# A change to a kernel

A Trainium2 kernel in raw Bass. Each change is traced through the code before it is run; then its result is given, and at the end why.

## The inputs

From the reference program:

~~~python
kernel_name = 'mk_pixart_seq_d4_seqx_r8_c75a26'
~~~

The reference program's inputs, by name, type and shape:

~~~text
x: float32 [16, 256, 128]
ctx_1024: float32 [16, 1601, 128]
cond_1024: float32 [16, 128]
L0_xcond_Wq: float32 [128, 128]
L0_xcond_bq: float32 [128]
L0_xcond_Wkv: float32 [128, 256]
L0_xcond_bkv: float32 [256]
L0_xcond_Wp: float32 [128, 128]
L0_xcond_bp: float32 [128]
L0_xcond_Wss_q: float32 [128, 256]
L0_xcond_bss_q: float32 [256]
L0_xcond_Wss_kv: float32 [128, 256]
L0_xcond_bss_kv: float32 [256]
L1_xcond_adaln_w: float32 [128, 768]
L1_xcond_adaln_b: float32 [768]
L1_xcond_qkv_w: float32 [128, 384]
L1_xcond_qkv_b: float32 [384]
L1_xcond_sa_proj_w: float32 [128, 128]
L1_xcond_sa_proj_b: float32 [128]
L1_xcond_q_w: float32 [128, 128]
L1_xcond_q_b: float32 [128]
L1_xcond_kv_w: float32 [128, 256]
L1_xcond_kv_b: float32 [256]
L1_xcond_ca_proj_w: float32 [128, 128]
L1_xcond_ca_proj_b: float32 [128]
L1_xcond_fc1_w: float32 [128, 512]
L1_xcond_fc1_b: float32 [512]
L1_xcond_fc2_w: float32 [512, 128]
L1_xcond_fc2_b: float32 [128]
L2_xcond_W_mod: float32 [128, 768]
L2_xcond_b_mod: float32 [768]
L2_xcond_W_qkv: float32 [128, 384]
L2_xcond_b_qkv: float32 [384]
L2_xcond_W_proj: float32 [128, 128]
L2_xcond_b_proj: float32 [128]
L2_xcond_W_qc: float32 [128, 128]
L2_xcond_b_qc: float32 [128]
L2_xcond_W_kvc: float32 [128, 256]
L2_xcond_b_kvc: float32 [256]
L2_xcond_W_cproj: float32 [128, 128]
L2_xcond_b_cproj: float32 [128]
L2_xcond_W_mlp1: float32 [128, 512]
L2_xcond_b_mlp1: float32 [512]
L2_xcond_W_mlp2: float32 [512, 128]
L2_xcond_b_mlp2: float32 [128]
L3_xcond_ln_gamma: float32 [128]
L3_xcond_ln_beta: float32 [128]
L3_xcond_Wq: float32 [128, 128]
L3_xcond_Wk: float32 [128, 128]
L3_xcond_Wv: float32 [128, 128]
L3_xcond_router_W: float32 [384, 3]
L3_xcond_router_b: float32 [3]
L3_xcond_e_w1: float32 [3, 384, 256]
L3_xcond_e_b1: float32 [3, 256]
L3_xcond_e_w2: float32 [3, 256, 128]
L3_xcond_e_b2: float32 [3, 128]
L3_xcond_gate_w1: float32 [384, 128]
L3_xcond_gate_b1: float32 [128]
L3_xcond_gate_w2: float32 [128, 128]
L3_xcond_gate_b2: float32 [128]
L3_xcond_out_w: float32 [128, 128]
L3_xcond_out_b: float32 [128]
~~~

## The kernel

This version passes the check below. Parts that the changes do not touch are left out, as marked.

~~~python
import numpy as np
import concourse.bass as bass
from concourse import mybir
from contextlib import ExitStack
B, N, D = 16, 256, 128
S = 1601
H, HD = 16, 8
EARLY = 3
G = 4
NG = H // G
NPAIR = NG // 2
STEP = 16
R9 = 9 * HD
MR = 96
NR = 16
# ... lines 16 to 19 left out
FULL = S // 128
LAST = S - FULL * 128
LN_EXP = "natural_log_exp_and_others"
CHUNKS = [(0, 401), (401, 400), (801, 400), (1201, 400)]
SPANS = [(0, 401), (400, 401), (800, 401), (1200, 401)]
CROSS_TILES = [128] * FULL + [LAST]
SELF_TILES = [128, 128]
M_L0 = dict(scq=0, shq=1, sck=2, shk=3)
M_L1 = dict(sh_a=4, sc_a=5, g_a=6, sh_m=7, sc_m=8, g_m=9)
M_L2 = dict(sh_a=10, sc_a=11, g_a=12, sh_m=13, sc_m=14, g_m=15)
NMOD = 16
MOD_SCALES = (0, 2, 5, 8, 11, 14)
# ... lines 32 to 39 stand in the diff
    main = [("mean", D), ("pick", 2 * G), ("ident", D), ("eps5", 1), ("eps6", 1), ("one", 1)]
    for a in ATT:
        main += [(a + "wq", D), (a + "wk", D), (a + "wv", D), (a + "wp", NPAIR * D), (a + "bv", NPAIR),
                 (a + "bq", 1), (a + "bk", 1), (a + "bp", 1)]
    for m in MLP:
# ... lines 45 to 58 left out
class Count:
    def __init__(self, start, per, batches):
        self.start, self.per, self.batches = dict(start), per, batches
    def at(self, name, b, k):
        return self.start.get(name, 0) + b * self.per[name] + k
    def after(self):
        return {n: self.start.get(n, 0) + self.batches * p for n, p in self.per.items()}
class Phase:
    def __init__(self, name, start, before):
        self.name, self.before = name, before
        self.cross = name in ("a0", "c1", "c2")
        self.raw = name == "c1"
        self.tiles = CROSS_TILES if self.cross else SELF_TILES
        self.nt = len(self.tiles)
        self.nk = sum(self.tiles)
        self.eps = "eps5" if name == "a0" else "eps6"
        self.mod = {"a0": (0, 1), "s1": (5, 4), "s2": (11, 10)}.get(name)
# ... lines 76 to 78 left out
        self.nm = G * len(SPANS) if self.cross else G // 2
        ctx = self.cross and not self.raw
        if self.cross:
            self.prep = ["mean", "square", "var", "norm", "q"]
            if ctx:
# ... lines 84 to 97 stand in the diff
            ctx_rstd=1 if ctx else 0, ctx_offset=1 if ctx else 0, ctx_normed=1 if ctx else 0,
            split_stored=16 + 16 * len(self.key_stores), stream_done=1 if self.gate is not None else 0,
            **{"packed_loaded%d" % g: 112 if self.cross else 64 for g in range(NG)}), B)
        self.shift_tile = self.nt - 2 if self.cross else self.nt - 1
    def after(self):
        return self.c.after()
    def maximum_at(self, slot):
        t, n = slot
        spread = max(n - 2, 1)
        return [j for j in range(self.nm) if min(j * spread // self.nm, n - 1) == t]
    def early(self, first, end):
# ... lines 109 to 115 stand in the diff
                at.update(v1=36, v2=40, v3=42)
# ... lines 117 to 123 stand in the diff
                          k0=4, k1=4, k2=5, k3=5, v0=6, v1=6, v2=7, v3=7)
        return [(at[n], "prep", n) for n in sorted(self.prep, key=lambda n: at[n])]
def head_rows():
    cross, own = [(h, h * S, (h + 1) * S) for h in range(1, G)], [(h, h * N, (h + 1) * N) for h in range(G)]
    return [[(2 * h + 2, c0, c1, 1.0) for h, c0, c1 in cross] + [(2, G * N, S, 1.0)] +
# ... lines 129 to 131 left out
class Element:
    def __init__(self, ph, b, prev, nxt, misc):
        self.ph, self.b, self.prev, self.nxt, self.misc = ph, b, prev, nxt, misc
        pieces = []
        if ph is None:
            if nxt:
                pieces += [(0, "prep", n) for n in nxt[0].prep]
            if prev:
                pieces += [(0, "post", n) for n in ("d", "e", "y")]
        else:
            if prev:
                at = dict(d=3, e=5, y=9) if ph.cross else dict(d=1, e=3, y=4)
                pieces += [(at[n], "post", n) for n in at]
            if nxt:
# ... lines 146 to 152 stand in the diff
    def group(self, g):
        return (self.ph, self.b, g) if g < NG else (*self.nxt, g - NG) if self.nxt else None
    def maxima(self, g, t):
        ahead, far, nt = self.group(g + 1), self.group(g + 2), self.ph.nt
        if not self.ph.cross or not ahead or not ahead[0].cross:
            return [(*ahead, j) for j in ahead[0].maximum_at((t, nt))] if ahead else []
        if t >= nt - EARLY:
            p = t - (nt - EARLY)
            return [(*far, j) for j in far[0].early(p, p + 1)] if far and far[0].cross else []
        return [(*ahead, j) for j in ahead[0].early(t + EARLY, t + EARLY + 1)]
    def maxima_behind(self, g, t):
        if self.ph.cross or g < NG - 1 or t < self.ph.nt - 1 or not self.nxt or not self.nxt[0].cross:
            return []
        return [(*self.nxt, 1, j) for j in self.nxt[0].early(0, EARLY)]
    def owner(self, role):
        return {"post": self.prev, "prep": self.nxt}[role]
    def use(self, role, name):
        return self.misc + self.uses.index((role, name))
    def here(self, slot):
        found = [(r, n) for s, r, n in self.pieces if s == slot]
        if found and found[0] in [("rows", "r%d" % g) for g in range(NG)]:
            return [], found
        return found[:1], found[1:]
def elements(ph, misc, chained, follows):
    last = B - 1
    out = {}
    out["before"] = None if chained else Element(None, None, None, (ph, 0), misc)
    misc += 0 if chained else len(out["before"].uses)
    out["first"] = Element(ph, 0, (chained, last) if chained else None, (ph, 1), misc)
    misc += len(out["first"].uses)
# ... lines 183 to 193 left out
        self.mod, self.gate = ((8, 7), 9) if name == "m1" else ((14, 13), 15)
# ... lines 195 to 199 left out
class LastPhase:
    def __init__(self, start):
# ... lines 202 to 207 left out
        nt = len(CROSS_TILES)
        one.update(l_max=2 * len(CHUNKS), l_maxed=2 * len(CHUNKS), l_scores=nt, l_probs=nt, l_pv=nt, l_acc=nt, l_pb=2,
                   l_pbc=2)
        self.c = Count({}, one, B)
        two = dict.fromkeys("""l_biases l_g2 l_tanh l_gate l_out l_delta l_stream""".split(), 1)
        two.update(l_hidden=7, l_silu=7, l_expert=3, l_w=3, l_routed=3)
        self.c2 = Count({}, two, B // 2)
        self.tail = dict(sum=1, spread=3, ev=5, logits=7, pb0=10, pb1=12)
        self.maxima = {4 + j: j for j in range(2 * len(CHUNKS))}
    def run(self, engine, loop, step, experts):
        step(0, 0, False, True)
        step(1, 1, True, True)
        with loop(engine, 1, B // 2 - 1) as i:
            step(i * 2, 0, True, True)
            experts(i + -1)
            step(i * 2 + 1, 1, True, True, i + -1)
        step(B - 2, 0, True, True)
        experts(B // 2 - 2)
        step(B - 1, 1, True, False, B // 2 - 2)
def build(nc, xT, ctxN, ctxT, wmod, wmain, w3, outT, phases):
# ... lines 228 to 230 left out
    start = dict(probs_full=3, pv_done=2, heads_copied=2)
# ... lines 232 to 234 left out
    for name in phases:
        before = plan[-1] if plan and isinstance(plan[-1], Phase) else None
        plan.append(Phase(name, start, before) if name in ATT else
                    MlpPhase(name, start) if name in MLP else LastPhase(start))
        if name != "l3":
            start = {**start, **plan[-1].after()}
    misc = 0
    for k, ph in enumerate(plan):
        if isinstance(ph, Phase):
# ... lines 244 to 263 stand in the diff
        return full_at.get((ph.before.name, B - 1, NG - 1)) if ph.before else None
    stream_total = {k: (ph.misc_after, ph.after().get("stream_done", 0) if not isinstance(ph, LastPhase) else 0)
                    for k, ph in enumerate(plan)}
    ctx = ExitStack()
    with ctx:
        def sb(name, shape, dt):
            return ctx.enter_context(nc.sbuf_tensor(name, shape, dt))
        sems = {}
        def sem(name):
            if name not in sems:
                sems[name] = ctx.enter_context(nc.semaphore(name))
            return sems[name]
        def wait(eng, name, n):
            if not (isinstance(n, int) and n <= 0):
                eng.wait_ge(sem(name), n)
# ... lines 279 to 281 left out
        KP = [sb("KP%d" % g, [128, G * S], bf16) for g in range(NG)]
        QP = [sb("QP%d" % g, [128, G * N], bf16) for g in range(NG)]
# ... lines 284 to 288 left out
        KSF = sb("KSF", [D, 3 * S + 1], bf16)
        KS = KSF[:, 0:3 * S].rearrange("p (r k) -> p r k", r=3)
        QS = sb("QS", [D, 3, N], bf16)
        REST = sb("REST", [D, N + S], f32)
# ... lines 293 to 318 left out
        MP = [ctx.enter_context(nc.psum_tensor("pair%d" % k, [128, 1024], f32)) for k in range(2)]
        OB, MISC = [ctx.enter_context(nc.psum_tensor("bank%d" % k, [128, 512], f32)) for k in (6, 7)]
        bank = SC + [MP[k][:, c:c + 512] for k in range(2) for c in (0, 512)] + [OB, MISC]
# ... lines 322 to 334 left out
        def wait_apart(eng, name, n):
            eng.wait_ge(sem(name), n)
            eng.sem_inc(sem("passed"), 1)
        def stream_ready(eng, ph):
            if ph is not None:
                wait(eng, "misc_free", ph.misc_after)
                wait(eng, "stream_done", ph.after().get("stream_done", 0))
        def before(ph):
# ... lines 343 to 380 left out
        def mlp_tensor(pe, ph):
            at = ph.c.at
            stream_ready(pe, before(ph))
            def mean(u):
                if u >= 2:
                    pe.wait_ge(sem("mlp_centered"), at("mlp_centered", u - 2, 1))
                nc.tensor.matmul(bank[u % 2][:, :], w("mean"), unit(X, u), start=True, stop=True).then_inc(
                    sem("mlp_mean"), 1)
            def var(u):
# ... lines 390 to 392 left out
                nc.tensor.matmul(bank[2 + u % 2][:, :], w("mean"), SQU[u % SETS], start=True, stop=True).then_inc(
# ... lines 394 to 413 left out
        def mlp_scalar(act, ph):
            at = ph.c.at
            def square(u):
# ... lines 417 to 438 left out
        def mlp_vector(dve, ph):
            at = ph.c.at
            def center(u):
# ... lines 442 to 444 left out
                nc.vector.tensor_tensor(XCU[u % SETS], unit(X, u), bank[u % 2][:, :], ALU.subtract).then_inc(
                    sem("mlp_centered"), 1)
            def norm(u):
# ... lines 448 to 476 left out
        def last_sync(sp, ph):
            at, at2 = ph.c.at, ph.c2.at
            def load(b, r):
                sp.dma_start(CTX_T[r][:, 0:S], ctxT[ds(b, 1)].rearrange("o d s -> (o d) s")).then_inc(
# ... lines 481 to 485 left out
            def store(i):
                sp.wait_ge(sem("l_stream"), at2("l_stream", i, 1))
                sp.dma_start(outT[:, ds(i * 2 * N, 2 * N)], X[:, ds(i * 2 * N, 2 * N)]).then_inc(
# ... lines 489 to 493 left out
            for r in range(2):
                sp.wait_ge(sem("l_pv"), at("l_pv", r, len(CROSS_TILES)))
                load(2 + r, r)
            with loop(sp, 1, B // 2 - 1) as i:
                for r in range(2):
                    sp.wait_ge(sem("l_pv"), at("l_pv", i * 2 + r, len(CROSS_TILES)))
# ... lines 500 to 503 left out
            sp.wait_ge(sem("out_stored"), 16 * (B // 2))
        def last_tensor(pe, ph):
# ... lines 506 to 517 left out
            def mean(u):
                if u >= 2:
                    pe.wait_ge(sem("l_centered"), at0("l_centered", u - 2, 1))
                nc.tensor.matmul(bank[u % 2][:, :], w("mean"), unit(X, u), start=True, stop=True).then_inc(
                    sem("l_mean"), 1)
            def project(u, name, need, free, first, lhsT, rhs):
# ... lines 524 to 526 left out
                nc.tensor.matmul(bank[first + u % 2][:, :], lhsT, rhs, start=True, stop=True).then_inc(sem(name), 1)
# ... lines 528 to 537 left out
            def maximum(b, r, j):
                if j == 0:
                    pe.wait_ge(sem("l_query"), at("l_query", b, 1))
                    pe.wait_ge(sem("l_ctxT%d" % r), (b - r) * 8 + 16)
                    wait(pe, "l_rowed", at("l_rowed", b, 0))
                else:
                    wait(pe, "l_maxed", at("l_maxed", b, j - len(MB) + 1))
# ... lines 545 to 547 left out
            def rows(b, r):
# ... lines 549 to 553 left out
            def tail(b, r, t):
                if t == ph.tail["sum"]:
                    pe.wait_ge(sem("l_acc"), at("l_acc", b, len(CROSS_TILES)))
                    wait(pe, "l_pbc", at("l_pbc", b, 0))
# ... lines 558 to 593 left out
            def step(b, r, prev, ahead, done=None):
                kn, kT = CTX_N[r], CTX_T[r]
                if done is not None:
                    pe.wait_ge(sem("l_w"), at2("l_w", done, 3))
                for t in range(len(CROSS_TILES) + 1):
# ... lines 599 to 601 left out
                    if t < len(CROSS_TILES):
                        kt, v = CROSS_TILES[t], r * len(CROSS_TILES) + t
                        wait(pe, "l_probs", at("l_probs", b, t - 1))
# ... lines 605 to 608 left out
                    if t:
                        kt, v = CROSS_TILES[t - 1], r * len(CROSS_TILES) + t - 1
                        if t == 1:
                            wait(pe, "l_heads", at("l_heads", b, 0))
# ... lines 613 to 617 left out
                    if ahead and t in ph.maxima:
                        if done is not None and ph.maxima[t] == 0:
                            pe.wait_ge(sem("l_tanh"), at2("l_tanh", done, 1))
                        if done is not None and ph.maxima[t] == 1:
                            pe.wait_ge(sem("l_delta"), at2("l_delta", done, 1))
# ... lines 623 to 656 left out
        def last_scalar(act, ph):
# ... lines 658 to 678 left out
            def tail(b, r, t):
                half = slice(r * N, (r + 1) * N)
# ... lines 681 to 689 left out
            def step(b, r, prev, ahead, done=None):
                for t, kt in enumerate(CROSS_TILES):
                    v = r * len(CROSS_TILES) + t
                    wait(act, "l_pv", at("l_pv", b, t - 1))
                    wait(act, "l_acc", at("l_acc", b, t - 1))
# ... lines 695 to 698 left out
                wait(act, "l_weighed", at("l_weighed", b, 0))
# ... lines 700 to 721 left out
        def last_vector(dve, ph):
# ... lines 723 to 739 left out
            def norms():
                for u in range(B // 2 + 4):
                    if u < B // 2:
# ... lines 743 to 745 left out
                        nc.vector.tensor_tensor(XCU[u % SETS], unit(X, u), bank[u % 2][:, :], ALU.subtract).then_inc(
# ... lines 747 to 765 left out
            def maximum(b, r, j):
                qt, c = j // len(CHUNKS), j % len(CHUNKS)
                after_b(b, "l_max", j + 1)
                nc.vector.tensor_reduce(MX[:, qt, c:c + 1], MB[j % 3][:, 0:CHUNKS[c][1]], AX.X, ALU.max).then_inc(
                    sem("l_maxed"), 1)
            def shifts(b, r):
# ... lines 772 to 777 left out
                nc.vector.tensor_tensor(NMB[r][:, 0:2, 1], NMF[:, 0:2], NMB[r][:, 0:2, 0], ALU.subtract).then_inc(
                    sem("l_shift_low"), 1)
            def tail(b, r, t):
# ... lines 781 to 790 left out
                elif t == ph.tail["logits"]:
# ... lines 792 to 800 left out
                    nc.vector.tensor_tensor(LT[:, 1, :].rearrange("p (t e) -> p t e", e=E3),
                                            LT[:, 0, :].rearrange("p (t e) -> p t e", e=E3),
                                            LT[:, 3, 0:2].unsqueeze(2).to_broadcast([128, 2, E3]),
                                            ALU.subtract).then_inc(sem("l_lsub"), 1)
# ... lines 805 to 815 left out
            def step(b, r, prev, ahead, done=None):
# ... lines 817 to 873 left out
        def _(sp):
            sp.dma_start(WM[:, :], wmod).then_inc(sem("wmod_loaded"), 16)
            first = COLS["s1wq"][0]
            sp.dma_start(W[:, 0:first], wmain[:, 0:first]).then_inc(sem("weights_loaded"), 16)
            sp.dma_start(X[:, 0:2 * N], xT[:, 0:2 * N]).then_inc(sem("x_loaded"), 16)
            def load_context(el, used):
                ph, b = el.nxt
                wait(sp, "misc_full", used)
                if ph.raw:
                    sp.dma_start(CT[:, 0:S], ctxT[ds(b, 1)].rearrange("o d s -> (o d) s")).then_inc(
                        sem("ctx_loaded"), 16)
                else:
                    sp.dma_start(CN[:, 0:FULL, :], ctxN[ds(b, 1), 0:FULL * 128, :].rearrange(
                        "o (p t) d -> (o p) t d", t=FULL)).then_inc(sem("ctx_loaded"), 16)
                    sp.dma_start(CN[0:LAST, FULL, :], ctxN[ds(b, 1), FULL * 128:S, :].rearrange(
                        "o p d -> (o p) d")).then_inc(sem("ctx_loaded"), 16)
            prepared = []
            def prepare(el, then=None):
                ph, b = el.nxt
                at = ph.c.at
                prepared.append(el)
                if ph.cross and (len(prepared) == 1 or not prepared[-2].nxt[0].cross):
                    load_context(el, el.misc)
                if el is plan[0].el["before"]:
                    sp.dma_start(X[:, 2 * N:B * N], xT[:, 2 * N:B * N]).then_inc(sem("rest_loaded"), 16)
                    sp.dma_start(W[:, first:NW], wmain[:, first:NW]).then_inc(sem("rest_loaded"), 16)
                for g in range(NG):
                    wait(sp, "packed_loaded%d" % g, at("packed_loaded%d" % g, b, 0))
                sp.wait_ge(sem("low_done"), at("low_done", b, 1))
# ... lines 903 to 909 stand in the diff
                for g in range(NG):
                    if then and then.nxt[0] is ph and g == (NG - 1 if ph.raw else NG - 2):
                        load_context(then, el.use("prep", "v3" if ph.raw else "t3") + 1)
                    if el.ph is None:
                        sp.wait_ge(sem("packs_set"), 2)
                        stream_ready(sp, before(ph))
                    else:
                        sp.wait_ge(sem("scores_full"), el.ph.c.at("scores_full", el.b, 2 * el.ph.nt * (g + 1)))
                    heads = 1 if ph.cross else G
                    for h in range(0, G, heads):
                        sp.dma_start(KP[g][0:R9, h * ph.nk:(h + heads) * ph.nk],
                                     kscr[:, G * g + h:G * g + h + heads, :].rearrange("r h k -> r (h k)").unsqueeze(
                                         1).to_broadcast([3 * HD, 3, heads * ph.nk])).then_inc(
                            sem("packed_loaded%d" % g), 16)
                    for r in range(3):
                        sp.dma_start(QP[g][24 * r:24 * r + 24, :],
                                     scr_q[:, :, G * g:G * g + G, :].rearrange("a d h q -> d a (h q)")).then_inc(
                            sem("packed_loaded%d" % g), 16)
            sp.wait_ge(sem("cleared"), 1)
            every = []
            for ph in plan:
                if isinstance(ph, Phase):
                    every += [ph.el["before"]] if ph.el["before"] else []
                    every += [ph.el["first"]] + [ph.el["middle"](i) for i in range(1, B - 1)]
                    every += [ph.el["last"]] if ph.el["last"].nxt else []
            for ph in plan:
                if isinstance(ph, Phase):
                    for el in every:
                        if el.ph is ph or el is ph.el["before"]:
                            k = every.index(el)
                            then = every[k + 1] if k + 1 < len(every) else None
                            prepare(el, then if then and then.nxt[0].cross else None)
                    if ph.name == "c2" and "l3" in phases:
                        stream_ready(sp, ph)
                        sp.dma_start(W3A, w3[:, 0:SPLIT3]).then_inc(sem("last_weights"), 16)
                        sp.dma_start(W3B, w3[:, SPLIT3:NW3]).then_inc(sem("last_weights"), 16)
                elif isinstance(ph, LastPhase):
                    last_sync(sp, ph)
            if not isinstance(plan[-1], LastPhase):
                stream_ready(sp, plan[-1])
                sp.dma_start(outT, X[:, :]).then_inc(sem("out_stored"), 16)
                sp.wait_ge(sem("out_stored"), 16)
        @block.tensor
        def _(pe):
# ... lines 954 to 969 left out
            def row_products(ph, g, out):
                c = 8 if ph.cross else 0
                for qt in range(2):
                    last = nc.tensor.matmul(out[MR:MR + NR, qt * 128:(qt + 1) * 128], NMB[g % 2][:, qt, c:c + NR],
                                            IDB[:, :], start=True, stop=True)
                return last
            def piece(el, role, name, cols=128):
                if name in NO_BANK:
                    return
                use = el.use(role, name)
                wait(pe, "misc_free", use)
                if role == "rows":
                    ph, b, g = el.group(int(name[1]) + 1)
                    pe.wait_ge(sem("shift_ready"), ph.c.at("shift_ready", b, g + 1))
                    row_products(ph, g, MISC).then_inc(sem("misc_full"), 1)
# ... lines 985 to 987 left out
                if name == "mean":
                    if ph.before and ph.before.gate is not None:
                        pe.wait_ge(sem("stream_done"), ph.before.c.at("stream_done", b, 1))
                    last = strips_of(cols, MISC[:, 0:N], w("mean"), xcols(b))
                elif name == "var":
                    pe.wait_ge(sem("squared"), at("squared", b, 1))
                    last = strips_of(cols, MISC[:, 0:N], w("mean"), SQ[:, 0:N])
                elif name == "q":
                    done = "normed" if ph.mod else "unit_done"
                    pe.wait_ge(sem(done), at(done, b, 1))
# ... lines 998 to 1000 left out
                elif name[0] == "t":
                    j = int(name[1])
                    pe.wait_ge(sem("ctx_normed"), at("ctx_normed", b, 1))
                    for k, t in enumerate(range(4 * j, min(4 * j + 4, ph.nt))):
                        last = nc.tensor.transpose(MISC[:, k * 128:(k + 1) * 128], CN[:, t, :], w("ident"))
                elif name[0] == "k":
                    c0, n = CHUNKS[int(name[1])]
# ... lines 1008 to 1010 left out
                elif name[0] == "v":
                    src = CT if ph.cross else XM
                    for k, t in enumerate(range(4 * int(name[1]), min(4 * int(name[1]) + 4, ph.nt))):
                        kt = ph.tiles[t]
                        last = strips_of(cols, MISC[0:kt, k * D:(k + 1) * D], src[:, t * 128:t * 128 + kt], w(ph.name + "wv"))
                elif name == "d":
# ... lines 1017 to 1019 left out
                elif name == "e":
# ... lines 1021 to 1023 left out
                elif name == "y":
                    for p in range(NPAIR):
                        last = strips_of(cols, MISC[:, 0:N], w(ph.name + "wp", p * D, D), ON[:, p * N:(p + 1) * N],
                                         start=(p == 0), stop=(p == NPAIR - 1))
                last.then_inc(sem("misc_full"), 1)
# ... lines 1029 to 1035 stand in the diff
                    c0 = h * ph.nk + t * 128
                    last = strips_of(cols, SC[half][0:kt, k * N:(k + 1) * N], KP[g][:, c0:c0 + kt],
                                     QP[g][:, h * N:(h + 1) * N])
                last.then_inc(sem("scores_full"), 1)
            def maximum(ph, b, g, j, cols=128):
                at = ph.c.at
# ... lines 1042 to 1048 stand in the diff
                        h, qt, (c0, n) = j // 4, j // 2 % 2, SPANS[j % 2 * 2 + k]
                        last = strips_of(cols, MP[j % 2][:, k * 512:k * 512 + n],
                                         QP[g][0:MR, h * N + qt * 128:h * N + qt * 128 + 128],
                                         KP[g][0:MR, h * ph.nk + c0:h * ph.nk + c0 + n])
                    else:
                        h = 2 * j + k
                        for qt in range(2):
                            last = strips_of(cols, MP[j % 2][:, (2 * qt + k) * N:(2 * qt + k + 1) * N],
                                             QP[g][0:MR, h * N + qt * 128:h * N + qt * 128 + 128],
                                             KP[g][0:MR, h * ph.nk:(h + 1) * ph.nk])
                last.then_inc(sem("max_full"), 1)
            def shift_rows(ph, b, g):
                pe.wait_ge(sem("shift_ready"), ph.c.at("shift_ready", b, g + 1))
                row_products(ph, g, MP[1]).then_inc(sem("rows_full"), 1)
            def head_values(ph, b, g, t):
                at, kt = ph.c.at, ph.tiles[t]
                if t == 0:
                    pe.wait_ge(sem("values_packed"), at("values_packed", b, g + 1))
                    if g % 2 == 0:
                        pe.wait_ge(sem("heads_copied"), at("heads_copied", b, g // 2))
                pe.wait_ge(sem("probs_full"), at("probs_full", b, 2 * (g * ph.nt + t + 1)))
                for h in range(G):
                    last = nc.tensor.matmul(OB[32 * h:32 * h + STEP + HD + 1, 0:N], VA[g % 2][0:kt, t, h, :],
                                            P[(g * ph.nt + t) % 2][0:kt, h * N:(h + 1) * N],
                                            start=(g % 2 == 0 and t == 0), stop=(g % 2 == 1 and t == ph.nt - 1))
                last.then_inc(sem("pv_done"), 1)
            def element(el):
                ph, b = el.ph, el.b
                last_tile = (el.prev[0], el.prev[1], NG - 1, el.prev[0].nt - 1) if el.prev else None
                for g in range(NG):
                    ahead = el.group(g + 1)
                    for t in range(ph.nt):
# ... lines 1081 to 1089 stand in the diff
                        for piece_ in among:
                            piece(el, *piece_, first if piece_[1] in SHORT else 128)
                        scores(ph, b, g, t, 1, first)
                        for j in js[third:2 * third]:
                            maximum(*j, first)
# ... lines 1095 to 1097 left out
                        for j in js[2 * third:]:
                            maximum(*j, then)
                        if ahead and not ph.cross and t == ph.shift_tile:
                            shift_rows(*ahead)
                        for piece_ in behind:
                            piece(el, *piece_, then if piece_[1] in SHORT else 128)
                        for j in el.maxima_behind(g, t):
                            maximum(*j)
            for ph in plan:
                if isinstance(ph, Phase):
                    if ph.el["before"]:
                        stream_ready(pe, before(ph))
                        for piece_ in sum(ph.el["before"].here(0), []):
                            piece(ph.el["before"], *piece_)
                        pe.wait_ge(sem("packs_set"), 2)
# ... lines 1113 to 1139 left out
        def _(act):
# ... lines 1141 to 1145 left out
            def piece(el, role, name):
                if role == "rows":
                    return
                ph, b = el.owner(role)
                at = ph.c.at
                use = None if name in NO_BANK else el.use(role, name)
                if name == "square":
                    act.wait_ge(sem("misc_free"), el.use(role, "mean") + 1)
                    nc.scalar.activation(SQ[:, 0:N], XC[:, 0:N], ACT.Square).then_inc(sem("squared"), 1)
                elif name == "var":
                    act.wait_ge(sem("misc_full"), use + 1)
                    nc.scalar.activation(LG[:, 0:N], MISC[:, 0:N], ACT.Ln, bias=w(ph.eps)).then_inc(sem("misc_free"), 1)
                    act.wait_ge(sem("misc_free"), use + 1)
                    nc.scalar.activation(RSTD[:, 0:N], LG[:, 0:N], ACT.Exp, scale=-0.5).then_inc(sem("rstd_done"), 1)
                elif name == "ctx_scale":
                    if ph.name == "a0":
                        act.wait_ge(sem("stats_done"), at("stats_done", b, 1))
                    nc.scalar.activation(CL[:, :], MV[:, b, :, 1], ACT.Ln, bias=w(ph.eps)).then_inc(sem("ctx_log"), 1)
                    act.wait_ge(sem("ctx_log"), at("ctx_log", b, 1))
                    nc.scalar.activation(CR[:, :], CL[:, :], ACT.Exp, scale=-0.5).then_inc(sem("ctx_rstd"), 1)
                elif name == "q" or name[0] == "k":
# ... lines 1167 to 1172 stand in the diff
                    else:
                        c0, n = CHUNKS[int(name[1])]
                        units = [("bk", 0, N + c0, n)]
                    for bias, c, r, n in units:
                        last = nc.scalar.activation(REST[:, r:r + n], MISC[:, c:c + n], ACT.Identity,
                                                    bias=w(ph.name + bias))
                    last.then_inc(sem("misc_free"), 1)
                elif name[0] == "t":
                    j = int(name[1])
                    n = 128 * min(4, ph.nt - 4 * j)
                    act.wait_ge(sem("misc_full"), use + 1)
# ... lines 1184 to 1186 left out
                    else:
                        last = nc.scalar.copy(CT[:, 512 * j:512 * j + n], MISC[:, 0:n])
                    last.then_inc(sem("misc_free"), 1)
                elif name[0] == "v":
                    j = int(name[1])
                    t0, n = 4 * j, min(4, ph.nt - 4 * j)
                    kt = ph.tiles[t0]
                    act.wait_ge(sem("misc_full"), use + 1)
                    if j == 0:
                        wait(act, "values_packed", at("values_packed", b, 0))
# ... lines 1197 to 1202 stand in the diff
                if half == 0:
                    act.wait_ge(sem("pv_done"), at("pv_done", b, v - 1))
                nc.scalar.activation(P[v % 2][0:kt, half * 2 * N:(half + 1) * 2 * N], SC[half][0:kt, :], ACT.Exp,
                                     scale=SCALE).then_inc(sem("probs_full"), 1)
            def copy_heads(ph, b, p):
                act.wait_ge(sem("pv_done"), ph.c.at("pv_done", b, (2 * p + 2) * ph.nt))
                nc.scalar.copy(RS[:, p * N:(p + 1) * N], OB[:, 0:N]).then_inc(sem("heads_copied"), 1)
            def element(el):
                ph, b = el.ph, el.b
                for g in range(NG):
                    for t in range(ph.nt):
                        among, behind = el.here(g * ph.nt + t)
                        exponentials(ph, b, g, t, 0)
                        for piece_ in among:
                            piece(el, *piece_)
                        exponentials(ph, b, g, t, 1)
                        if t == 0 and g == 2:
                            if el.prev:
                                act.wait_ge(sem("misc_free"), el.use("post", "e") + 1)
# ... lines 1222 to 1227 stand in the diff
                if isinstance(ph, Phase):
# ... lines 1229 to 1234 stand in the diff
                    element(ph.el["last"])
                    if ph.el["after"]:
                        copy_heads(ph, B - 1, 1)
                elif isinstance(ph, MlpPhase):
                    mlp_scalar(act, ph)
# ... lines 1240 to 1242 left out
        def _(dve):
# ... lines 1244 to 1264 left out
            for k, step in enumerate(head_rows()):
                dve.wait_ge(sem("keys_cleared"), k + 1)
                for g in range(2):
                    for rows, c0, c1, value in step:
                        last = nc.vector.memset(KP[g][MR:MR + rows, c0:c1], value)
                last.then_inc(sem("keys_cleared"), 1)
            dve.wait_ge(sem("keys_cleared"), 4)
            dve.sem_inc(sem("packs_set"), 1)
# ... lines 1273 to 1275 left out
            nc.vector.tensor_tensor(MODT[:, :].rearrange("p (k b) -> p k b", b=B),
                                    MISC[:, 0:NMOD * B].rearrange("p (k b) -> p k b", b=B),
                                    WM[:, NMOD * D:NMOD * (D + 1)].unsqueeze(2).to_broadcast([D, NMOD, B]),
# ... lines 1279 to 1282 left out
            last.then_inc(sem("mod_done"), 1)
            dve.wait_ge(sem("mod_done"), 1)
            dve.wait_ge(sem("x_loaded"), 16)
            def spread_rows(g):
                nc.vector.tensor_copy(QP[g][MR:MR + NR, N:G * N].rearrange("p (h q) -> p h q", q=N),
# ... lines 1288 to 1298 stand in the diff
                    dve.wait_ge(sem("misc_full"), use + 1)
                    nc.vector.tensor_copy(QP[g][MR:MR + NR, 0:N], MISC[MR:MR + NR, 0:N]).then_inc(sem("misc_free"), 1)
                    dve.wait_ge(sem("misc_free"), use + 1)
                    spread_rows(g)
                    return
                ph, b = el.owner(role)
                at = ph.c.at
                use = None if name in NO_BANK else el.use(role, name)
                if name == "mean":
                    dve.wait_ge(sem("misc_full"), use + 1)
                    nc.vector.tensor_tensor(XC[:, 0:N], xcols(b), MISC[:, 0:N], ALU.subtract).then_inc(
                        sem("misc_free"), 1)
                elif name == "norm":
                    dve.wait_ge(sem("rstd_done"), at("rstd_done", b, 1))
                    dst = XN if ph.mod else XM
                    nc.vector.tensor_tensor(dst[:, 0:N], XC[:, 0:N], RSTD[:, 0:N], ALU.mult).then_inc(
                        sem("unit_done"), 1)
                    if ph.mod:
# ... lines 1317 to 1322 stand in the diff
                        dve.wait_ge(sem("ctx_loaded"), at("ctx_loaded", b, 32))
                    nc.vector.bn_stats(ST[:, t, :], CN[:, t, :]).then_inc(sem("stats_read"), 1)
                    for done in range(max(t - 1, 0), t + 1 if t == FULL else t):
                        wait_apart(dve, "stats_read", at("stats_read", b, done + 1))
                        last = nc.vector.bn_aggr(MV[:, b, done, :], ST[:, done, :])
                        if done == FULL:
                            last.then_inc(sem("stats_done"), 1)
                elif name == "ctx_norm":
                    dve.wait_ge(sem("ctx_rstd"), at("ctx_rstd", b, 1))
                    dve.wait_ge(sem("ctx_loaded"), at("ctx_loaded", b, 32))
                    if ph.kvmod:
                        nc.vector.tensor_scalar(KVM[:, :].unsqueeze(2),
# ... lines 1335 to 1339 left out
                elif name == "d":
                    dve.wait_ge(sem("misc_full"), use + 1)
                    nc.vector.reciprocal(RDN[:, :], MISC[:, 0:2 * H]).then_inc(sem("misc_free"), 1)
                    dve.wait_ge(sem("misc_free"), use + 1)
                    nc.vector.tensor_scalar(RDX[:, :].rearrange("p (h r) -> p h r", r=STEP),
                                            RDN[:, :].unsqueeze(2).to_broadcast([128, 2 * H, STEP]), 1.0, None,
                                            ALU.mult).then_inc(sem("inverse_ready"), 1)
                elif name == "e":
                    dve.wait_ge(sem("misc_full"), use + 1)
                    nc.vector.tensor_tensor(ON[:, :], RS[:, :], MISC[:, :], ALU.mult).then_inc(sem("misc_free"), 1)
                elif name == "y":
                    bias = BPT[:, ph.layer:ph.layer + 1]
                    dve.wait_ge(sem("misc_full"), use + 1)
                    if ph.gate is None:
                        nc.vector.scalar_tensor_tensor(out=xcols(b), in0=MISC[:, 0:N], scalar=bias,
                                                       in1=xcols(b), op0=ALU.add, op1=ALU.add).then_inc(
                            sem("misc_free"), 1)
                    else:
                        nc.vector.tensor_scalar(XU[:, :], MISC[:, 0:N], bias, modcol(ph.gate, b),
                                                ALU.add, ALU.mult).then_inc(sem("misc_free"), 1)
                        dve.wait_ge(sem("misc_free"), use + 1)
# ... lines 1361 to 1374 left out
            def shifts(ph, b, g):
# ... lines 1376 to 1382 left out
                nc.vector.tensor_tensor(NMD[g % 2][:, :, :, 1], NMF[:, :].rearrange("p (q h) -> p q h", q=2),
                                        NMD[g % 2][:, :, :, 0], ALU.subtract).then_inc(sem("shift_ready"), 1)
# ... lines 1385 to 1407 left out
            for ph in plan:
                if isinstance(ph, Phase):
                    if ph.el["before"]:
# ... lines 1411 to 1415 left out
                        dve.wait_ge(sem("packs_set"), 2)
# ... lines 1417 to 1433 left out
                elif isinstance(ph, MlpPhase):
# ... lines 1435 to 1438 left out
        def _(pool):
            for g in range(NG):
                last = nc.gpsimd.memset(QP[g][:, :], 0.0)
# ... lines 1442 to 1445 left out
            for k, step in enumerate(head_rows()):
                for g in range(2, NG):
                    for rows, c0, c1, value in step:
                        last = nc.gpsimd.memset(KP[g][MR:MR + rows, c0:c1], value)
                last.then_inc(sem("ones_set"), 1)
                pool.wait_ge(sem("ones_set"), k + 1)
            pool.sem_inc(sem("packs_set"), 1)
            pool.wait_ge(sem("cleared"), 1)
            def piece(el, role, name):
                if role != "prep":
# ... lines 1456 to 1458 left out
                if name == "ctx_norm":
                    wait_apart(pool, "ctx_offset", at("ctx_offset", b, 1))
                    for t in range(ph.nt):
                        last = nc.gpsimd.tensor_scalar(CN[:, t, :], CN[:, t, :], CR[:, t:t + 1], CO[:, t:t + 1],
                                                       ALU.mult, ALU.add)
# ... lines 1464 to 1471 stand in the diff
                    first = 0 if name == "q" else 1 + int(name[1])
                    if name == "q":
                        wait(pool, "split_stored", at("split_stored", b, 0))
                    pool.wait_ge(sem("misc_free"), el.use(role, name) + 1)
                    for k, (dst, c, n, r) in enumerate(units):
                        rest = REST[:, r:r + n]
                        nc.gpsimd.tensor_copy(dst[:, 0, c:c + n], rest).then_inc(sem("high_done"), 1)
                        wait_apart(pool, "high_done", at("high_done", b, first + k + 1))
                        nc.gpsimd.tensor_tensor(rest, rest, dst[:, 0, c:c + n], ALU.subtract).then_inc(
                            sem("rest_done"), 1)
                        wait_apart(pool, "rest_done", at("rest_done", b, first + k + 1))
                        nc.gpsimd.tensor_copy(dst[:, 1, c:c + n], rest).then_inc(sem("mid_done"), 1)
                        pool.wait_ge(sem("mid_done"), at("mid_done", b, first + k + 1))
                        nc.gpsimd.tensor_tensor(dst[:, 2, c:c + n], rest, dst[:, 1, c:c + n],
                                                ALU.subtract).then_inc(sem("low_done"), 1)
            def pack_values(prev, ph, b, g, el):
                at = ph.c.at
                if g == 0:
                    pool.wait_ge(sem("misc_free"), el.use("prep", "v3" if ph.cross else "v0") + 1)
                if g >= 2:
                    wait_apart(pool, "pv_done", at("pv_done", b, (g - 1) * ph.nt))
                elif prev:
                    wait_apart(pool, "pv_done", prev[0].c.at("pv_done", prev[1], (g + 3) * prev[0].nt))
                else:
                    stream_ready(pool, before(ph))
                nc.gpsimd.tensor_copy(
                    VA[g % 2][:, 0:ph.nt, :, STEP * (g % 2):STEP * (g % 2) + HD],
                    VN[:, 0:ph.nt, G * HD * g:G * HD * (g + 1)].rearrange("p t (h d) -> p t h d", d=HD)).then_inc(
# ... lines 1500 to 1587 left out
~~~

## The check

Each version is built for the chip and then run in the instruction-level simulator with its race detector on. The run must end, and the outputs must be finite and agree with the reference within bounds. A version can fail by a data race, a semaphore race, a deadlock, NaN or inf, wrong values, a read of memory that it has not written, or a refusal by the build. The simulator fills memory that was never written with NaN and refuses most reads of bytes that still belong to an earlier tile.

## Change 1, to the kernel above

~~~diff
--- before.py
+++ after.py
@@ -32,8 +32,8 @@
 ATT = ["a0", "s1", "c1", "s2", "c2"]
 MLP = ["m1", "m2"]
 STATS = ["stats%d" % t for t in range(FULL + 1)]
-SHORT = ["mean", "var", "q", "k0", "k1", "k2", "k3", "d", "e", "y"]
-NO_BANK = ["square", "norm", "ctx_scale", "ctx_norm"] + STATS
+SHORT = ["mean", "var", "q", "k0", "k1", "k2", "k3", "v0", "v1", "v2", "v3", "d", "e", "y"]
+NO_BANK = ["square", "norm", "part", "ctx_scale", "ctx_norm"] + STATS
 PHASES = ("a0", "s1", "c1", "m1", "s2", "c2", "m2", "l3")
 def _columns():
     cols, at = {}, 0
@@ -84,14 +84,14 @@
                 self.prep += (STATS if name == "a0" else []) + ["ctx_scale", "ctx_norm", "t0", "t1", "t2", "t3"]
             self.prep += ["k0", "k1", "k2", "k3", "v0", "v1", "v2", "v3"]
         else:
-            self.prep = ["mean", "square", "var", "norm", "q", "v0"]
-        units = 5 if self.cross else 2
-        self.key_stores = [(3, 0, CHUNKS[2][0]), (5, CHUNKS[2][0], S - CHUNKS[2][0])] if self.cross else [(2, 0, N)]
+            self.prep = ["mean", "square", "var", "norm", "q", "part", "v0"]
+        units = 5 if self.cross else 1
+        self.key_stores = [(3, 0, CHUNKS[2][0]), (5, CHUNKS[2][0], S - CHUNKS[2][0])] if self.cross else [(0, 0, N)]
         self.c = Count(start, dict(
             scores_full=2 * self.nt * NG, probs_full=2 * self.nt * NG, pv_done=self.nt * NG,
             heads_copied=NPAIR, inverse_ready=1, max_full=self.nm * NG, max_done=self.nm * NG,
             shift_step=2 * NG, shift_ready=NG, values_packed=NG,
-            squared=1, rstd_done=1, unit_done=1, normed=1 if self.mod else 0,
+            key_step=0 if self.cross else 4, squared=1, rstd_done=1, unit_done=1, normed=1 if self.mod else 0,
             high_done=units, rest_done=units, mid_done=units, low_done=units,
             ctx_loaded=0 if not self.cross else (16 if self.raw else 32),
             stats_done=1 if name == "a0" else 0, stats_read=FULL + 1 if name == "a0" else 0, ctx_log=1 if ctx else 0,
@@ -109,7 +109,7 @@
         return [j for j in range(self.nm) if first <= j * self.nt // self.nm < end]
     def prep_slots(self, host):
         if host.cross:
-            at = dict(mean=0, square=1, var=2, norm=2, q=6, v0=34)
+            at = dict(mean=0, square=1, var=2, norm=2, q=6, part=7, v0=34)
             if self.cross:
                 at.update({n: j * 8 // 13 for j, n in enumerate(STATS)})
                 at.update(ctx_scale=8, ctx_norm=8, t0=14, t1=15, k0=16, k1=18, t2=19, t3=20, k2=21, k3=23)
@@ -117,7 +117,7 @@
                 if self.raw:
                     at.update(k0=10, k1=15, k2=17, k3=19)
         else:
-            at = dict(mean=0, square=0, var=1, norm=1, q=2, v0=5)
+            at = dict(mean=0, square=0, var=1, norm=1, q=2, part=2, v0=5)
             if self.cross:
                 at.update({n: 1 for n in STATS})
                 at.update(ctx_scale=1, ctx_norm=2, t0=3, t1=3, t2=3, t3=3,
@@ -146,7 +146,7 @@
                 pieces += nxt[0].prep_slots(ph)
             if ph.cross:
                 for g in range(NG if nxt else NG - 1):
-                    pieces.append((g * ph.nt + ph.nt - 2, "rows", "r%d" % g))
+                    pieces.append((g * ph.nt + ph.nt - 3, "rows", "r%d" % g))
         self.pieces = sorted(pieces, key=lambda x: x[0])
         self.uses = [(role, n) for _, role, n in self.pieces if n not in NO_BANK]
         self.slots = 1 if ph is None else ph.nt * NG
@@ -244,20 +244,16 @@
             follows = plan[k + 1] if k + 1 < len(plan) and isinstance(plan[k + 1], Phase) else None
             ph.el, misc = elements(ph, misc, ph.before, follows)
         ph.misc_after = misc
-    rows_at, full_at, done, full = {}, {}, 0, 0
+    rows_at, full_at = {}, {}
     for ph in plan:
         if isinstance(ph, Phase):
             if ph.el["before"]:
-                rows_at[ph.name, 0, 0], full_at[ph.name, 0, 0] = done, full
-                done, full = done + 1, full + 1
+                full_at[ph.name, 0, 0] = len(full_at)
             for el in [ph.el["first"]] + [ph.el["middle"](i) for i in range(1, B - 1)] + [ph.el["last"]]:
                 for g in range(NG if el.nxt else NG - 1):
                     t_ph, t_b, t_g = el.group(g + 1)
-                    rows_at[t_ph.name, t_b, t_g] = done
-                    done += 1
-                    if not ph.cross:
-                        full_at[t_ph.name, t_b, t_g] = full
-                        full += 1
+                    table = rows_at if ph.cross else full_at
+                    table[t_ph.name, t_b, t_g] = len(table)
     def rows_before(ph, b, g):
         if g or b:
             return full_at.get((ph.name, b, g - 1) if g else (ph.name, b - 1, NG - 1))
@@ -903,7 +899,10 @@
                 sp.dma_start(scr_q.rearrange("a d h q -> (d h) a q"), QS[:, :, :]).then_inc(sem("split_stored"), 16)
                 kscr = scr_k if ph.cross else scr_ks
                 for made, k0, n in ph.key_stores:
-                    sp.wait_ge(sem("low_done"), at("low_done", b, made))
+                    if ph.cross:
+                        sp.wait_ge(sem("low_done"), at("low_done", b, made))
+                    else:
+                        sp.wait_ge(sem("key_step"), at("key_step", b, 4))
                     sp.dma_start(kscr[:, :, k0:k0 + n].rearrange("(r d) h k -> (d h) r k", r=3),
                                  KS[:, :, k0:k0 + n]).then_inc(sem("split_stored"), 16)
                 sp.wait_ge(sem("split_stored"), at("split_stored", b, ph.c.per["split_stored"]))
@@ -1029,7 +1028,10 @@
             def scores(ph, b, g, t, half, cols):
                 at, kt = ph.c.at, ph.tiles[t]
                 if t == 0:
-                    pe.wait_ge(sem("rows_done"), rows_at[ph.name, b, g] + 1)
+                    if (ph.name, b, g) in full_at:
+                        pe.wait_ge(sem("rows_upper" if half else "rows_lower"), full_at[ph.name, b, g] + 1)
+                    else:
+                        pe.wait_ge(sem("rows_done"), rows_at[ph.name, b, g] + 1)
                 pe.wait_ge(sem("probs_full"), at("probs_full", b, 2 * (g * ph.nt + t) + half - 1))
                 for k in range(2):
                     h = 2 * half + k
@@ -1042,7 +1044,8 @@
                 if j == 0:
                     pe.wait_ge(sem("packed_loaded%d" % g), at("packed_loaded%d" % g, b, ph.c.per["packed_loaded%d" % g]))
                 elif j == 1 and rows_before(ph, b, g) is not None:
-                    pe.wait_ge(sem("rows_copied"), rows_before(ph, b, g) + 1)
+                    pe.wait_ge(sem("rows_lower"), rows_before(ph, b, g) + 1)
+                    pe.wait_ge(sem("rows_upper"), rows_before(ph, b, g) + 1)
                 wait(pe, "max_done", at("max_done", b, g * ph.nm + j - 1))
                 for k in range(2):
                     if ph.cross:
@@ -1081,9 +1084,7 @@
                         js = el.maxima(g, t)
                         third = -(-len(js) // 3)
                         among, behind = el.here(g * ph.nt + t)
-                        first, then = 128, 128
-                        if ph.cross:
-                            first, then = 32, 32
+                        first, then = 32, 32
                         scores(ph, b, g, t, 0, first)
                         for j in js[:third]:
                             maximum(*j, first)
@@ -1167,6 +1168,7 @@
                     act.wait_ge(sem("misc_full"), use + 1)
                     if name == "q":
                         wait(act, "low_done", at("low_done", b, 0))
+                        wait(act, "key_step", at("key_step", b, 0))
                         units = [("bq", 0, 0, N)]
                         if not ph.cross:
                             units.append(("bk", N, N, N))
@@ -1197,6 +1199,11 @@
                     nc.scalar.copy(VN[0:kt, t0:t0 + n, :],
                                    MISC[0:kt, 0:n * D].rearrange("p (t d) -> p t d", d=D)).then_inc(
                         sem("misc_free"), 1)
+            def copy_rows(ph, b, g):
+                act.wait_ge(sem("rows_full"), full_at[ph.name, b, g] + 1)
+                nc.scalar.copy(QP[g][MR:MR + NR, 0:2 * N].rearrange("p (h q) -> p h q", q=N),
+                               MP[1][MR:MR + NR, 0:N].unsqueeze(1).to_broadcast([NR, 2, N])).then_inc(
+                    sem("rows_lower"), 1)
             def exponentials(ph, b, g, t, half):
                 at, kt, v = ph.c.at, ph.tiles[t], g * ph.nt + t
                 act.wait_ge(sem("scores_full"), at("scores_full", b, 2 * v + half + 1))
@@ -1222,6 +1229,8 @@
                             copy_heads(ph, b, 0)
                         elif t == 0 and g == 0 and el.prev:
                             copy_heads(*el.prev, 1)
+                        if el.group(g + 1) and not ph.cross and t == ph.shift_tile:
+                            copy_rows(*el.group(g + 1))
                         for piece_ in behind:
                             piece(el, *piece_)
             for ph in plan:
@@ -1229,6 +1238,9 @@
                     if ph.el["before"]:
                         for piece_ in sum(ph.el["before"].here(0), []):
                             piece(ph.el["before"], *piece_)
+                    if ph.el["before"]:
+                        act.wait_ge(sem("packs_set"), 2)
+                        copy_rows(ph, 0, 0)
                     element(ph.el["first"])
                     for i in range(1, B - 1):
                         element(ph.el["middle"](i))
@@ -1288,11 +1300,10 @@
                                       QP[g][MR:MR + NR, 0:N].unsqueeze(1).to_broadcast([NR, G - 1, N])).then_inc(
                     sem("rows_done"), 1)
             def copy_rows(ph, b, g):
-                full = full_at[ph.name, b, g]
-                dve.wait_ge(sem("rows_full"), full + 1)
-                nc.vector.tensor_copy(QP[g][MR:MR + NR, 0:N], MP[1][MR:MR + NR, 0:N]).then_inc(sem("rows_copied"), 1)
-                dve.wait_ge(sem("rows_copied"), full + 1)
-                spread_rows(g)
+                dve.wait_ge(sem("rows_full"), full_at[ph.name, b, g] + 1)
+                nc.vector.tensor_copy(QP[g][MR:MR + NR, 2 * N:4 * N].rearrange("p (h q) -> p h q", q=N),
+                                      MP[1][MR:MR + NR, 0:N].unsqueeze(1).to_broadcast([NR, 2, N])).then_inc(
+                    sem("rows_upper"), 1)
             def piece(el, role, name):
                 if role == "rows":
                     use, g = el.use(role, name), el.group(int(name[1]) + 1)[2]
@@ -1317,6 +1328,18 @@
                         dve.wait_ge(sem("unit_done"), at("unit_done", b, 1))
                         nc.vector.tensor_scalar(XM[:, 0:N], XN[:, 0:N], modcol(ph.mod[0], b), modcol(ph.mod[1], b),
                                                 ALU.mult, ALU.add).then_inc(sem("normed"), 1)
+                elif name == "part":
+                    rest, step = REST[:, N:2 * N], at("key_step", b, 0)
+                    wait(dve, "split_stored", at("split_stored", b, 0))
+                    dve.wait_ge(sem("misc_free"), el.use(role, "q") + 1)
+                    nc.vector.tensor_copy(KS[:, 0, 0:N], rest).then_inc(sem("key_step"), 1)
+                    wait_apart(dve, "key_step", step + 1)
+                    nc.vector.tensor_tensor(rest, rest, KS[:, 0, 0:N], ALU.subtract).then_inc(sem("key_step"), 1)
+                    wait_apart(dve, "key_step", step + 2)
+                    nc.vector.tensor_copy(KS[:, 1, 0:N], rest).then_inc(sem("key_step"), 1)
+                    wait_apart(dve, "key_step", step + 3)
+                    nc.vector.tensor_tensor(KS[:, 2, 0:N], rest, KS[:, 1, 0:N], ALU.subtract).then_inc(
+                        sem("key_step"), 1)
                 elif name[:5] == "stats":
                     t = int(name[5:])
                     if t == 0:
@@ -1464,8 +1487,6 @@
                     last.then_inc(sem("ctx_normed"), 1)
                 elif name == "q" or name[0] == "k":
                     units = [(QS, 0, N, 0)] if name == "q" else []
-                    if name == "q" and not ph.cross:
-                        units.append((KS, 0, N, N))
                     if name[0] == "k":
                         c0, n = CHUNKS[int(name[1])]
                         units.append((KS, c0, n, N + c0))
~~~

### Trace

1. The hunks in order.
- `SHORT` gains v0..v3 (32-column strips); `NO_BANK` gains "part".
- Self `prep` gains "part"; `units` 2→1; self `key_stores` becomes (0,0,N); new counter `key_step`, 4 per self element.
- `prep_slots`: `part=7` (cross host), `part=2` (self host).
- "rows" piece moves from slot nt-2 to nt-3.
- `rows_at` and `full_at` become separate tables.
- SP: the self key store waits on `key_step`.
- `scores`: waits on `rows_lower`/`rows_upper` or `rows_done`.
- `maximum` j==1: waits on both new semaphores instead of `rows_copied`.
- `first, then = 32, 32` for self phases too.
- ACT "q": waits on `key_step`.
- New ACT `copy_rows`: reads MP[1], writes QP[g] columns 0:2N; two call sites.
- DVE `copy_rows`: reads MP[1], writes QP[g] columns 2N:4N.
- New DVE "part": REST[:, N:2N] into KS.
- Pool "q" drops the KS unit.

2. The two `copy_rows`. PE `shift_rows` runs `row_products(ph, g, MP[1]).then_inc(sem("rows_full"), 1)`, writing partitions 96:112, columns 0:256 of MP[1]. That is 1024 bytes in the first bank of the pair, quadrant 3. ACT now runs `act.wait_ge(sem("rows_full"), full_at[...] + 1)` and reads `MP[1][MR:MR + NR, 0:N]`. DVE waits on the same value of `rows_full` and reads the same slice. The DVE call sites are left out; the old function had this name and the passing code needed `rows_copied` from it for every `full_at` entry, and the new PE waits on `rows_upper` need it likewise.

3. Does anything order the ACT read against the DVE read? First trip: phase a0, b=0, g=0, `full_at` = 0. ACT finishes the "before" pieces, waits `packs_set` ≥ 2, then `rows_full` ≥ 1, then copies. DVE shows `dve.wait_ge(sem("packs_set"), 2)`, and its copy waits `rows_full` ≥ 1. ACT does not wait on `rows_upper`. The DVE function does not wait on `rows_lower`. The only waits on those two semaphores in the diff are PE's, and they come after the copies. Both reads are released by one increment of `rows_full`.

4. Is a read beside a read harmful here? The Trainium skill, "PSUM — Partial Sum Buffer", states that two engines on one bank × quadrant at once raise `PSUM_COLLISION`, a ScalarE read with a VectorE read included, and that the colliding readers mostly get wrong data. Both operands are bank MP[1][:, 0:512], partitions 96:112. This is an unordered pair of accesses in one bank and quadrant, present from the first element. It repeats in s1 at every group: with nt=2 and `shift_tile`=1, each `shift_rows(*ahead)` frees both copies together.

5. Writers against these reads. The next PE write to MP[1] is `maximum` with odd j. At j==1 it waits `rows_lower` and `rows_upper` ≥ `rows_before`+1, which covers both readers where an entry exists. For (a0,0,1): `rows_before` = `full_at[a0,0,0]` = 0, so both waits are for 1. For (a0,0,2) there is no entry and MP[1] holds no rows. In s1 the entry always exists for g ≥ 1. This side closes on those two lines.

6. Counts. The PHASES chain gives a0 a "before" (entry 0); s1 is chained, so (s1,0,0) is made by a0's last element and lands in `rows_at`. s1's elements fill `full_at` 1, 2, …, including (c1,0,0) from s1's last element. In `table[k] = len(table)` the right side is evaluated first, so indices run 0, 1, 2. `rows_done` now comes only from `spread_rows` in the "rows" piece, once per `rows_at` entry: (a0,0,1)→0, (a0,0,2)→1, and so on. ACT copies once per "before" and once per self (g, `shift_tile`) with `el.group(g + 1)`, the same condition as PE's `shift_rows`. For s2 after m1, the "before" copy takes the next index. Both counters agree with their waits.

7. `scores` halves. Half 0 uses h=0,1, columns 0:2N, written by ACT and covered by `rows_lower`. Half 1 uses h=2,3, columns 2N:4N, written by DVE and covered by `rows_upper`. Later t follow in PE order. The ACT write to QP[g] rows 96:112 follows `rows_full`, which completes after every earlier `scores` matmul on QP[g]; the skill page "TensorE: Matmul & The Clock Gate" states that matmuls complete in program order. The SP loads touch rows 0:72 only. For (a0,0,0) the Pool memset of QP is behind `packs_set` ≥ 2 on ACT.

8. ACT queue position. In a self element ACT does exp(1,0), exp(1,1), possibly heads, then `copy_rows`, then the "behind" pieces. PE does scores, maxima, `shift_rows`, then "behind". `shift_rows` needs `shift_ready` from DVE, whose element loop is left out. The printed lines show no cycle between ACT and PE.

9. "part". REST[:, N:2N] is written by ACT "q" as unit ("bk", N, N, N); `misc_free` ≥ use("q")+1 covers it. The four DVE steps are separated by waits on `key_step` +1, +2, +3. KS overwrite against the earlier store: `split_stored` at (b,0). SP stores after `key_step` at (b,4): b=0 needs 4, b=15 needs 64 in s1. The next ACT "q" waits `key_step` at (b,0), 4 for b=1. For c1, per=0 and start=64, so its q, and the k pieces after it, follow the last part. Pool works in columns 0:N of REST, disjoint. `low_done` is now 1 per self element, matching SP's wait at (b,1) and the dropped unit. Slot order: with a self host, `q=2, part=2` keep list order under a stable sort, so q precedes part. Operands are SBUF, same start partition, dtypes as in the Pool version.

10. "rows" at nt-3. With nt=13 the slots are 10, 23, 36, 49. Maxima for the next group: `early(t+3, t+4)` at t=9 gives j·13//16 = 12, so j=15 is issued at t=9, before slot 10. For a self next phase, `maximum_at` places j=0 at t=0 and j=1 at 11//2 = 5. Slot 23 also holds k3 and slot 36 holds v1; prep pieces are listed first, so the rows piece falls into "behind", the same in `uses` order on all engines. Slot 10 holds raw k0 likewise. The DVE point at which `shifts` runs is left out.

11. Strips. `strips_of` is left out. For v3, kt=65 would be cut in 32-column strips, as `scores` already is with kt=65. The printed lines show no fault, and none decides the case.

12. Weighing. The semaphore counts, KS/REST ordering and QP writes close on quoted lines. The ACT and DVE reads of MP[1] bank 0, quadrant 3, hang on one increment with no order between them on any schedule, and this arises at (a0,0,0), before the unseen matters of steps 8, 10 and 11 could act. The forecast is a PSUM bank conflict reported as a race at the first pair of `copy_rows`.

Verdict before the run: it fails with a data race (chance of passing: 20 in 100).

### Result

The version failed with a data race.

~~~text
PsumBankConflict: PSUM bank conflict (core 0): Activation READ(pair1) and the earlier DVE READ(pair1) both use PSUM bank 4, partitions 96-127, and nothing orders them: the earlier instruction is DVE instruction #105 and engine Activation is only synchronized with DVE instructions through #104.
Prior Instruction I-128991 : DVE TensorCopy wait:S[rows_full]>=1 out=[dt.bfloat16@QP0_set+98816:[[1024, 16], [1, 512]]] in=[dt.float32@pair1_set+98304:[[1024, 16], [0, 2], [1, 256]]]  update:S[rows_upper]++1
Current Instruction I-111460 : ACT TensorCopy wait:S[rows_full]>=1 out=[dt.bfloat16@QP0_set+98304:[[1024, 16], [1, 512]]] in=[dt.float32@pair1_set+98304:[[1024, 16], [0, 2], [1, 256]]]  update:S[rows_lower]++1
~~~

## Trying a fix

Steps 3 and 4 found this fault: the Activation and DVE reads of `pair1`, bank 4, partitions 96-127, both wait only for `rows_full` >= 1. One copy must wait for the other; the DVE copy should wait, since ACT's copy precedes its "behind" pieces.

~~~diff
--- before.py
+++ after.py
@@ -1301,5 +1301,5 @@
                     sem("rows_done"), 1)
             def copy_rows(ph, b, g):
-                dve.wait_ge(sem("rows_full"), full_at[ph.name, b, g] + 1)
+                dve.wait_ge(sem("rows_lower"), full_at[ph.name, b, g] + 1)
                 nc.vector.tensor_copy(QP[g][MR:MR + NR, 2 * N:4 * N].rearrange("p (h q) -> p h q", q=N),
                                       MP[1][MR:MR + NR, 0:N].unsqueeze(1).to_broadcast([NR, 2, N])).then_inc(
~~~

ACT raises `rows_lower` only after its read, which itself follows `rows_full`, so the DVE read now follows both the PE write and the ACT read. ACT's copy does not wait for `rows_upper`, so the printed lines show no cycle, and the counts match one to one. The remaining risk is a second fault: the "rows" piece now stands at nt-3 while `shift_tile` is nt-2, and the place of DVE's `shifts` is left out. A pass is somewhat more likely than not. Chance of passing: 66 in 100.

The patched version passed the check.

The run confirms that ordering the DVE read behind `rows_lower` ends the conflict and that no second fault appears; the patched version was not run on a chip. The patch cures the fault: the two reads can no longer meet. It gives up their overlap and keeps the split of the copies. Letting ACT wait on `rows_upper` instead was not tried; whether that closes a cycle depends on DVE lines that are left out. The pass also answers the forecast's doubt, which rested on left-out lines, about `shifts` in the simulator.

## Why change 1 failed

The rule stands in the Trainium skill, "PSUM — Partial Sum Buffer": two engines must not use one bank × quadrant at once, even when both only read. A shared wait on PE's increment orders each reader behind the writer and neither behind the other.

In the passing kernel only DVE copied the rows out of that slice, and `spread_rows` worked from QP in SBUF.

By that page a chip is harmed when the reads overlap: status 1004 and mostly wrong data for the readers (not run).

The trace in hindsight. Steps 3 and 4 decided it, and both hold.

Step 5 is false in "In s1 the entry always exists for g ≥ 1": (s1,0,0) is made by a0's last element and lands in `rows_at`, as step 6 says, so `rows_before` for (s1,0,1) is None and `maximum` waits on neither new semaphore there. This does no harm, because those rows went through MISC and not `MP[1]`. Step 8's "possibly heads" cannot occur before `copy_rows` at that tile: both `copy_heads` calls in `element` need t == 0, and `shift_tile` is 1. Neither slip touches the verdict.

Step 2 inferred the left-out DVE call sites; the DVE instruction in the message confirms the first of those calls. Steps 8, 10 and 11 rested on left-out lines; the patched version changes only the wait in DVE's `copy_rows` and passes, which settles them for the simulator only.

To carry over. Where two engines access PSUM, as when the evacuation of a result is split across ScalarE and VectorE, check that the accesses lie in different banks or quadrants, or that one is ordered after the other, directly or through other waits; a shared wait on the producer orders neither against the other.
